# Modulated causal grouped-query attention followed by output projection and LoRA linear layer

A Trainium2 kernel in raw Bass, and a series of changes to it. Each change is traced through the code, then its result is given.

Three blocks run on one core: `modulation` builds shift, scale and gate rows, `attention` computes causal attention with 32 heads over 8 key/value groups, and `linear_half` applies the output projection and the linear layer with its LoRA part. In `attention` every engine walks the same list of steps, once per batch, inside a `Fori` loop for all but the last, and carries out its own part of each step. The lead steps normalize, modulate and project the first chunks; for a batch with a predecessor they are woven into groups 6 and 7 of that predecessor. Three PSUM score slots, a three-place ring of probabilities and single buffers such as `cf` and `cn` are reused throughout. Counting semaphores wrapped in `Signal` order the reuse, with the batch number built into their thresholds.

## The inputs

The reference program's inputs, by name, type and shape:

~~~text
L0_attn_resid: float32 [4, 1024, 1024]
L0_attn_Wq: float32 [1024, 1024]
L0_attn_Wk: float32 [1024, 256]
L0_attn_Wv: float32 [1024, 256]
L0_attn_Wo: float32 [1024, 1024]
L0_ffn_lora_A: float32 [8, 16, 1024]
L0_ffn_lora_B: float32 [8, 1024, 16]
L0_ffn_W: float32 [1024, 1024]
L0_ffn_bias: float32 [1024]
L0_ffn_lora_weights: float32 [8]
L0_c: float32 [4, 1024]
L0_wmod: float32 [1024, 6144]
~~~

## The kernel

This version passes the check below. Parts that the changes do not touch are left out, as marked.

~~~python
from contextlib import ExitStack
import concourse.bass as bass
from concourse import mybir
from concourse.alu_op_type import AluOpType as ALU
import math
import numpy as np
F32 = mybir.dt.float32
F32R = mybir.dt.float32r
BF16 = mybir.dt.bfloat16
ACT = mybir.ActivationFunctionType
AX = mybir.AxisListType
P = 128
B, T, D = 4, 1024, 1024
H, KV, DH = 32, 8, 32
G = H // KV
DC = D // P
TT = T // P
HALF = 512
NMOD = 6
NLORA, RANK = 8, 16
LORA_SCALE = 2.0
EPS = 1e-5
SM_SCALE = 1.0 / math.sqrt(DH)
MASKED = -1e30
MHI, MLO = 3 * DH, 3 * DH + 1
KS = MLO + 1
CHUNKS = [("k", 0), ("k", 1), ("q", 0), ("v", 0), ("v", 1)] + [("q", c) for c in range(1, KV)]
LEAD = 3
FIRST_V = LEAD
OF_GROUP = 4
EXP_UNITS = []
for _hf in range(2):
    for _j in range(4 * _hf + 4):
        _lo = max(HALF * _hf, P * _j)
        _n = HALF * (_hf + 1) - _lo
        for _hs in ([(0, 1), (2, 3)] if _n > 256 else [(0, 1, 2, 3)]):
            EXP_UNITS.append((_hf, _j, _hs, _lo, _n))
NE = len(EXP_UNITS)
RING_UNITS = [u for u in range(NE) if EXP_UNITS[u][1] > 0]
NR = len(RING_UNITS)
FIRST_OF = [min(u for u in range(NE) if EXP_UNITS[u][0] == hf) for hf in range(2)]
LAST_OF = [max(u for u in range(NE) if EXP_UNITS[u][0] == hf) for hf in range(2)]
LAST_FIRST_KEYS = [max(u for u in range(NE) if EXP_UNITS[u][:2] == (hf, 0)) for hf in range(2)]
RING_DONE = [sum(EXP_UNITS[u][0] <= hf for u in RING_UNITS) for hf in range(2)]
MAX_UNITS = []
for _i in range(TT):
    _n = P * (_i + 1)
    for _hs in ([(0, 1, 2, 3)] if _n <= 256 else [(0, 1), (2, 3)] if _n <= 512 else [(0,), (1,), (2,), (3,)]):
        MAX_UNITS.append((_i, _hs, _n))
NM = len(MAX_UNITS)
XB = 4
RING = 3
PS = 3
INV = 4
ST_DMAS = 15
def lead_steps():
    ticks = [[] for _ in range(2 * (NE + 2))]
    ticks[0] += [("mod",)] + [("load_x", t) for t in range(XB)] + [("load", 0)]
    for p in range(TT // 2):
        s = 6 * p
        for i, t in enumerate((2 * p, 2 * p + 1)):
            ticks[s + i].append(("stats", t))
            ticks[s + 3 + i].append(("norm", t))
            ticks[s + 4 + i].append(("turn", t))
            if t + XB < TT:
                ticks[s + 4 + i].append(("load_x", t + XB))
            ticks[s + 4 + i].append(("modulate", t))
            ticks[s + 5 + i].append(("split", t))
        ticks[s + 2].append(("std", p))
        ticks[s + 3].insert(0, ("rstd", p))
    ticks[18] += [("weights", 0), ("load", 1)]
    for c in range(LEAD):
        first = NE + 2 + 6 + 5 * c
        for n in range(2 * DC):
            ticks[first + n // 4].append(("project", c, n // DC, n % DC))
        ticks[first + 3] += [("weights", c + 1), ("load", c + 2)]
        for hf in range(2):
            ticks[first + 2 + 2 * hf] += [("rope", c, hf, 0), ("rope", c, hf, 1)]
    ticks[-1].append(("stack", 0))
    return ticks
def attention_steps(ahead):
    lead = lead_steps()
    steps, maxes = [("weights", FIRST_V + 1), ("load", FIRST_V + 2)], list(range(NM))
    for n in range(6 * DC):
        c, hf, kc = LEAD + n // (2 * DC), n // DC % 2, n % DC
        steps.append(("project", c, hf, kc))
        if n == 2 * DC - 1:
            steps += [("weights", LEAD + 2), ("load", LEAD + 3)]
        if n % 2 and maxes:
            steps.append(("max", 0, maxes.pop(0)))
        if n % DC == 2 and 0 < n // DC <= 4:
            steps.append(("turn_v", n // DC - 1))
        if n == 5 * DC + 2:
            steps += [("rope", LEAD + 2, 0, 0), ("rope", LEAD + 2, 0, 1)]
    steps += [("split_max", 0), ("turn_max", 0), ("weights", LEAD + 3), ("load", LEAD + 4),
              ("rope", LEAD + 2, 1, 0), ("rope", LEAD + 2, 1, 1)]
    steps = [(0, x) for x in steps]
    for g in range(KV):
        c = g + 2 + OF_GROUP
        nxt, proj = g + 1 < KV, c < len(CHUNKS)
        maxes = list(range(NM)) if nxt else []
        steps.append((0, ("start", g)))
        if nxt:
            steps.append((0, ("stack", g + 1)))
        for t in range(NE + 2):
            now = []
            if t < NE:
                now.append(("scores", g, t))
            if t >= 2:
                now.append(("values", g, t - 2))
            if g and t == 1:
                now.append(("sum", g - 1, 1))
            if t == 15:
                now.append(("sum", g, 0))
            if t >= 7:
                for _ in range(2):
                    if maxes:
                        now.append(("max", g + 1, maxes.pop(0)))
            if g and 2 <= t < 6:
                now.append(("invert", g - 1, 1, t - 2))
            if 16 <= t < 20:
                now.append(("invert", g, 0, t - 16))
            if nxt and t == 18:
                assert not maxes
                now.append(("split_max", g + 1))
            if nxt and t == 19:
                now.append(("turn_max", g + 1))
            if proj:
                if 1 <= t < 1 + DC:
                    now.append(("project", c, 0, t - 1))
                if 10 <= t < 10 + DC:
                    now.append(("project", c, 1, t - 10))
                for hf, first in ((0, 9), (1, 18)):
                    if first <= t < first + 2:
                        now.append(("rope", c, hf, t - first))
                if t == 20 and c + 1 < len(CHUNKS):
                    now += [("weights", c + 1)] + ([("load", c + 2)] if c + 2 < len(CHUNKS) else [])
            steps += [(0, x) for x in now]
            if ahead and g >= KV - 2:
                steps += [(1, x) for x in lead[(g - (KV - 2)) * (NE + 2) + t]]
    steps.append((0, ("sum", KV - 1, 1)))
    steps += [(0, ("invert", KV - 1, 1, i)) for i in range(INV)]
    return steps
def score_slots(steps):
    at, users, out = 0, [None] * PS, {}
    for s in steps:
        if s[1][0] in ("max", "scores", "turn_max", "sum", "turn", "turn_v"):
            out[s[1]] = (at % PS, users[at % PS])
            users[at % PS] = s
            at += 1
    return out
LEAD_STEPS = [(0, x) for tick in lead_steps() for x in tick]
STEPS = {ahead: attention_steps(ahead) for ahead in (False, True)}
class Signal:
    def __init__(self, nc, ctx, name, per, step=1):
        self.sem, self.per, self.step = ctx.enter_context(nc.semaphore(name)), per, step
    def at(self, rnd, k):
        rnd, later = rnd if isinstance(rnd, tuple) else (rnd, 0)
        return rnd * (self.per * self.step) + (k + later * self.per) * self.step
def modulation(nc, consts, c_in, wmod_in, modv, mod_cols):
    NB = NMOD * D // HALF
    with ExitStack() as ctx:
        def sb(name, shape, dt=F32):
            return ctx.enter_context(nc.sbuf_tensor(name, shape, dt))
        wm = sb("wm", [P, 8, DC, HALF])
        crow = sb("crow", [B, D])
        erow = sb("erow", [B, D])
        srow = sb("srow", [B, D])
# ... lines 169 to 173 left out
        acc = [ctx.enter_context(nc.psum_tensor(f"acc{i}", [P, HALF], F32)) for i in range(NB // 4)]
        cps = ctx.enter_context(nc.psum_tensor("cps", [P, DC * B], F32))
        tps = [ctx.enter_context(nc.psum_tensor(f"tps{i}", [P, HALF], F32)) for i in range(NB // 4)]
        sem = {n: ctx.enter_context(nc.semaphore(n)) for n in (
            "m_c", "m_exp", "m_one", "m_rec", "m_silu", "m_colp", "m_col", "m_zero", "m_acc",
            "m_row", "m_sgn", "m_sg2", "m_abs", "m_mag", "m_gate", "m_turn", "m_cols", "m_out")}
        loaded = [ctx.enter_context(nc.semaphore(f"m_w{i}")) for i in range(NB)]
        block = ctx.enter_context(nc.Block())
        @block.sync
        def _(sp):
            sp.dma_start(crow[:, :], c_in).then_inc(sem["m_c"], 16)
            for n in range(NB):
                if n >= 8:
                    sp.wait_ge(sem["m_acc"], n // 4 - 1)
                sp.dma_start(wm[:, n % 8], wmod_in[:, n * HALF:(n + 1) * HALF].rearrange(
                    "(k p) n -> p k n", p=P)).then_inc(loaded[n], 16)
            sp.wait_ge(sem["m_row"], NB)
            sp.wait_ge(sem["m_gate"], NB)
            for n in range(NB):
                sp.dma_start(modv[:, n * HALF:(n + 1) * HALF],
                             mrows[32 * (n % 4):32 * (n % 4) + B, n // 4, :]).then_inc(sem["m_out"], 16)
            sp.wait_ge(sem["m_out"], 16 * NB)
        @block.scalar
        def _(act):
            act.wait_ge(sem["m_c"], 16)
            nc.scalar.activation(erow[:, :], crow[:, :], ACT.Exp, scale=-1.0).then_inc(sem["m_exp"], 1)
            act.wait_ge(sem["m_zero"], 1)
            for n in range(NB):
                act.wait_ge(sem["m_acc"], n // 4 + 1)
                q = slice(32 * (n % 4), 32 * (n % 4) + B)
                nc.scalar.copy(mrows[q, n // 4, :], acc[n // 4][q, :]).then_inc(sem["m_row"], 1)
        @block.vector
        def _(dve):
            nc.vector.memset(mrows[:, :, :], 0.0).then_inc(sem["m_zero"], 1)
            dve.wait_ge(sem["m_exp"], 1)
            nc.vector.tensor_scalar(erow[:, :], erow[:, :], 1.0, None, ALU.add).then_inc(sem["m_one"], 1)
            dve.wait_ge(sem["m_one"], 1)
            nc.vector.reciprocal(srow[:, :], erow[:, :]).then_inc(sem["m_rec"], 1)
            dve.wait_ge(sem["m_rec"], 1)
            nc.vector.tensor_tensor(srow[:, :], srow[:, :], crow[:, :], ALU.mult).then_inc(sem["m_silu"], 1)
            dve.wait_ge(sem["m_colp"], 1)
            nc.vector.tensor_copy(scol[:, :, :], cps[:, :].rearrange("p (k b) -> p k b", b=B)).then_inc(sem["m_col"], 1)
            gates = 0
            for n in range(NB):
                part = n // 2
                q = slice(32 * (n % 4), 32 * (n % 4) + B)
                row = mrows[q, n // 4, :]
                dve.wait_ge(sem["m_row"], n + 1)
                if part in (2, 5):
                    gates += 1
                    nc.vector.tensor_scalar(sgn[q, :], row, 0.0, 2.0, ALU.is_ge, ALU.mult).then_inc(sem["m_sgn"], 1)
                    nc.vector.tensor_scalar(mag[q, :], row, -1.0, None, ALU.mult).then_inc(sem["m_abs"], 1)
                    dve.wait_ge(sem["m_sgn"], gates)
                    nc.vector.tensor_scalar(sgn[q, :], sgn[q, :], -1.0, None, ALU.add).then_inc(sem["m_sg2"], 1)
                    dve.wait_ge(sem["m_abs"], gates)
                    nc.vector.scalar_tensor_tensor(out=mag[q, :], in0=mag[q, :], scalar=0.25, in1=row,
                                                   op0=ALU.max, op1=ALU.max).then_inc(sem["m_mag"], 1)
                    dve.wait_ge(sem["m_mag"], gates)
                    dve.wait_ge(sem["m_sg2"], gates)
                    nc.vector.tensor_tensor(row, mag[q, :], sgn[q, :], ALU.mult).then_inc(sem["m_gate"], 1)
                elif part in (1, 4):
                    nc.vector.tensor_scalar(row, row, 1.0, None, ALU.add).then_inc(sem["m_gate"], 1)
                else:
                    nc.vector.tensor_scalar(row, row, 0.0, None, ALU.add).then_inc(sem["m_gate"], 1)
            for part, dst in ((1, 0), (0, 1), (4, 2), (3, 3)):
                for h in range(2):
                    n = 2 * part + h
                    dve.wait_ge(sem["m_turn"], n // 4 + 1)
                    src = tps[n // 4][:, :].rearrange("p (k q b) -> p k q b", k=4, q=4)[:, :, n % 4, 0:B]
                    nc.vector.tensor_copy(mod_cols[:, 4 * h:4 * h + 4, dst, :], src).then_inc(sem["m_cols"], 1)
            dve.wait_ge(sem["m_cols"], 8)
        @block.tensor
        def _(pe):
            pe.wait_ge(sem["m_silu"], 1)
            for k in range(DC):
                last = nc.tensor.transpose(cps[:, k * B:(k + 1) * B], srow[:, k * P:(k + 1) * P], ident[0:B, 0:B])
            last.then_inc(sem["m_colp"], 1)
            pe.wait_ge(sem["m_col"], 1)
            for a in range(NB // 4):
                for q in range(4):
                    pe.wait_ge(loaded[4 * a + q], 16)
                for k in range(DC):
                    for q in range(4):
                        last = nc.tensor.matmul(acc[a][32 * q:32 * q + B, :], scol[:, k, :],
                                                wm[:, (4 * a + q) % 8, k, :], start=(k == 0), stop=(k == DC - 1))
                last.then_inc(sem["m_acc"], 1)
            pe.wait_ge(sem["m_gate"], NB)
            for a in range(NB // 4):
                for k in range(4):
                    last = nc.tensor.transpose(tps[a][:, k * P:(k + 1) * P], mrows[:, a, k * P:(k + 1) * P], ident)
                last.then_inc(sem["m_turn"], 1)
def attention(nc, consts, x_in, wq_in, wk_in, wv_in, mod_cols, rope_in, ctx_out):
    with ExitStack() as ctx:
        def sb(name, shape, dt=F32):
            return ctx.enter_context(nc.sbuf_tensor(name, shape, dt))
# ... lines 269 to 273 left out
        V = sb("v", [P, TT, KV * DH])
# ... lines 275 to 281 left out
        qr = sb("proj_roped", [P, HALF])
        cf = sb("ctx_raw", [P, HALF])
        cn = sb("ctx_norm", [P, HALF])
        negm = sb("neg_max", [P, G, TT])
        mhl = sb("neg_max_hilo", [P, P], F32R)
# ... lines 287 to 293 left out
        identb = sb("ident_bf", [P, P], BF16)
        ident = consts[:, 0:P]
        ones = sb("ones_v", [P, DH])
        xt = [kT[:, i // 2, i % 2, :].bitcast(F32) for i in range(XB)]
        xh = [qT[:, i, :].bitcast(F32) for i in range(2)]
        wB = [qs[:, 1, 0, :].rearrange("p (k n) -> p k n", k=DC), qs[:, 1, 1, :].rearrange("p (k n) -> p k n", k=DC)]
        sc = [ctx.enter_context(nc.psum_tensor(f"scores{i}", [P, 2 * HALF], F32)) for i in range(PS)]
        cps = ctx.enter_context(nc.psum_tensor("ctx_ps", [P, HALF], F32))
        pps = ctx.enter_context(nc.psum_tensor("proj_ps", [P, HALF], F32))
        def sig(name, per, step=1):
            return Signal(nc, ctx, name, per, step)
        NC = len(CHUNKS)
        NRP = 2 * (2 + KV)
        init = ctx.enter_context(nc.semaphore("a_init"))
        init2 = ctx.enter_context(nc.semaphore("a_rope"))
        passed_sp, passed_dve = (ctx.enter_context(nc.semaphore(n)) for n in ("passed_sp", "passed_dve"))
        s_x = [sig(f"x_loaded{i}", TT // XB, 16) for i in range(XB)]
        s_cur = sig("mod_ready", 1)
        s_bn, s_ag = (sig(n, TT) for n in ("bn_stats", "bn_aggr"))
        s_ve, s_sd, s_rs, s_nb = (sig(n, TT // 2) for n in ("var_eps", "std_ready", "rstd_ready", "shift_ready"))
# ... lines 314 to 320 left out
        s_vt, s_ve2 = sig("v_turned", 4), sig("v_ready", 4)
        s_sh, s_rc, s_rm, s_rp, s_rh, s_rl = (sig(n, NRP) for n in (
            "rot_ready", "cos_done", "sin_done", "roped", "rope_hi", "rope_lo"))
        s_st = [sig(f"stack_loaded{i}", KV // 2, 16 * ST_DMAS) for i in range(2)]
        s_p1, s_mx = sig("max_scores", KV * NM), sig("max_taken", KV * NM)
        s_mh, s_ml, s_mt, s_me = (sig(n, KV) for n in ("max_hi", "max_lo", "max_turned", "max_rows"))
        s_mr = [sig(f"max_stacked{i}", KV // 2, 32) for i in range(2)]
        s_p2, s_ex, s_pv = sig("exp_scores", KV * NE), sig("probs_ready", KV * NE), sig("values_done", KV * NE)
        s_ad = sig("probs_added", KV * NR)
        s_sm, s_st2, s_ce, s_cn = (sig(n, 2 * KV) for n in ("sums_ready", "sums_taken", "ctx_taken", "ctx_ready"))
        s_ri = sig("sums_inverted", 2 * KV * INV)
        s_co = sig("ctx_stored", 2 * KV, 16)
        block = ctx.enter_context(nc.Block())
        def chunk_slot(c):
            if c == FIRST_V + 1:
                return wB, None
            return wA, (FIRST_V if c == FIRST_V + 2 else c - 1)
        def rope_index(c, hf):
            kind, n = CHUNKS[c]
            return 2 * n + hf if kind == "k" else 4 + 2 * n + hf
        def ring_place(g, u):
            r = NR * g + RING_UNITS.index(u)
            before = r - RING
            return r % RING, (None if before < 0 else (before // NR, RING_UNITS[before % NR])), r
        def probs(g, u):
            hf, j, hs, lo, n = EXP_UNITS[u]
            if j == 0:
                return acc[:, hf, hs[0]:hs[-1] + 1, :]
            v = ring[:, ring_place(g, u)[0], :]
            if n > 256:
                return v.rearrange("p (h n) -> p h n", h=2)[:, :, 0:n]
            return v[:, 0:G * n].rearrange("p (h n) -> p h n", h=G)
        def of_batch(ap, r):
            b, later = r
            part = ap[b + later:b + later + 1] if isinstance(b, int) else ap[later:][bass.ds(b, 1)]
            return part.rearrange("a p n -> (a p) n") if len(ap.shape) == 3 else part
        def wait_slot(pe, b, step, slots):
            if slots[step][1] is None:
                pe.wait_ge(s_hm.sem, s_hm.at(b, TT))
                return
            later, before = slots[step][1]
            r = (b, later)
            if before[0] == "max":
                pe.wait_ge(s_mx.sem, s_mx.at(r, NM * before[1] + before[2] + 1))
            elif before[0] == "scores":
                pe.wait_ge(s_ex.sem, s_ex.at(r, NE * before[1] + before[2] + 1))
            elif before[0] == "turn_max":
                pe.wait_ge(s_me.sem, s_me.at(r, before[1] + 1))
            elif before[0] == "turn_v":
                pe.wait_ge(s_ve2.sem, s_ve2.at(r, before[1] + 1))
            elif before[0] == "turn":
                pe.wait_ge(s_hm.sem, s_hm.at(r, before[1] + 1))
            else:
                pe.wait_ge(s_st2.sem, s_st2.at(r, 2 * before[1] + before[2] + 1))
        def batch_end(eng, b):
            for s, k in ((s_pv, KV * NE), (s_sm, 2 * KV), (s_ex, KV * NE), (s_cn, 2 * KV), (s_ad, KV * NR),
                         (s_co, 2 * KV))[:6 if eng is not nc.sync else 5]:
                eng.wait_ge(s.sem, s.at(b, k))
        @block.sync
        def _(sp):
            def load_x(r, ahead, t):
                if t >= XB:
                    sp.wait_ge(s_ht.sem, s_ht.at(r, t - XB + 1))
                elif ahead and t == 0:
                    sp.wait_ge(s_st[1].sem, s_st[1].at(r, 0))
                sp.wait_ge(init2, 16)
                sp.dma_start(xt[t % XB], of_batch(x_in[:, t * P:(t + 1) * P, :], r)).then_inc(s_x[t % XB].sem, 16)
            def load_weights(r, ahead, c):
                if c or ahead:
                    sp.wait_ge(s_wl.sem, s_wl.at(r, c))
                    sp.wait_ge(s_wh.sem, s_wh.at(r, c))
                kind, n = CHUNKS[c]
                w = {"q": wq_in, "k": wk_in, "v": wv_in}[kind]
                sp.dma_start(wf[:, :, :], w[:, n * P:(n + 1) * P].rearrange("(k p) n -> p k n", p=P)
                             ).then_inc(s_w.sem, 16)
            def stack(r, ahead, g):
                s = g % 2
                if g >= 2:
                    sp.wait_ge(s_p2.sem, s_p2.at(r, NE * (g - 1))).then_inc(passed_sp, 1)
                elif g == 0 and ahead:
                    sp.wait_ge(s_p2.sem, s_p2.at(r, -NE)).then_inc(passed_sp, 1)
                sp.wait_ge(s_rl.sem, s_rl.at(r, 4 + 2 * g + 2))
                for row, part in enumerate((0, 0, 1)):
# ... lines 404 to 410 left out
            def store(r, g, hf):
                sp.wait_ge(s_cn.sem, s_cn.at(r, 2 * g + hf + 1))
                sp.wait_ge(init2, 16)
                sp.dma_start(of_batch(ctx_out[:, g, :, hf * HALF:(hf + 1) * HALF], r),
                             cn[:, :]).then_inc(s_co.sem, 16)
            def walk(b, steps):
                for ahead, step in steps:
                    r = (b, ahead)
                    if step[0] == "load_x":
                        load_x(r, ahead, step[1])
                    elif step[0] == "load":
                        load_weights(r, ahead, step[1])
                    elif step[0] == "stack":
                        stack(r, ahead, step[1])
                    elif step[0] == "turn_max":
                        g = step[1]
                        sp.wait_ge(s_me.sem, s_me.at(r, g + 1))
                        for i in range(2):
                            sp.dma_start(qs[MHI + i:MHI + i + 1, g % 2, :, :].rearrange(
                                "a h (i n) -> a (h i) n", n=P).bitcast(F32),
                                         mrow[G * TT * i:G * TT * (i + 1), :].bitcast(F32)).then_inc(s_mr[g % 2].sem, 16)
                    elif step[0] == "invert" and step[3] == INV - 1:
                        store(r, step[1], step[2])
            sp.dma_start(rope[:, :, :], rope_in).then_inc(init2, 16)
            sp.wait_ge(init2, 16)
            walk(0, LEAD_STEPS)
            with sp.Fori(0, B - 1) as b:
                walk(b, STEPS[True])
                batch_end(sp, b)
                sp.wait_ge(s_co.sem, s_co.at(b, 2 * KV)).then_inc(passed_sp, 1)
            walk(B - 1, STEPS[False])
            batch_end(sp, B - 1)
            sp.wait_ge(s_co.sem, s_co.at(B - 1, 2 * KV))
        @block.scalar
        def _(act):
            nc.scalar.copy(identb[:, :], consts[:, 0:P]).then_inc(init, 1)
            nc.scalar.copy(maskS[:, :], consts[:, P:2 * P]).then_inc(init, 1)
            for h in range(G):
                nc.scalar.copy(maskT[:, h, :], consts[:, 2 * P:3 * P]).then_inc(init, 1)
            def split(r, ahead, t):
                act.wait_ge(s_hf.sem, s_hf.at(r, t + 1))
                if ahead and t == 0:
# ... lines 453 to 455 left out
            def w_hi(r, ahead, c):
                act.wait_ge(s_w.sem, s_w.at(r, c + 1))
                slot, before = chunk_slot(c)
                if before is not None and (before >= 0 or ahead):
                    act.wait_ge(s_pj.sem, s_pj.at(r, 2 * before + 2))
                nc.scalar.activation(slot[0], wf[:, :, :], ACT.Copy).then_inc(s_wh.sem, 1)
            def take(r, ahead, c, hf):
                e = 2 * c + hf
                act.wait_ge(s_pj.sem, s_pj.at(r, e + 1))
                if e:
                    c0, h0 = (e - 1) // 2, (e - 1) % 2
                    if CHUNKS[c0][0] == "v":
                        act.wait_ge(s_vt.sem, s_vt.at(r, 2 * CHUNKS[c0][1] + h0 + 1))
                    else:
                        act.wait_ge(s_sh.sem, s_sh.at(r, rope_index(c0, h0) + 1))
                elif ahead:
                    act.wait_ge(s_sh.sem, s_sh.at(r, 0))
                nc.scalar.copy(qf[:, :], pps[:, :]).then_inc(s_pe.sem, 1)
            def rope_hi(r, c, hf):
                kind, n = CHUNKS[c]
                act.wait_ge(s_rp.sem, s_rp.at(r, rope_index(c, hf) + 1))
                if kind == "q" and n:
# ... lines 478 to 480 left out
            def walk(b, steps):
                slots = score_slots(steps)
                for ahead, step in steps:
# ... lines 484 to 487 left out
                    elif step[0] == "norm":
                        t = step[1]
                        act.wait_ge(s_nb.sem, s_nb.at(r, t // 2 + 1))
                        nc.scalar.activation(xt[t % XB], xt[t % XB], ACT.Identity, scale=sd[:, t % 2, 2:3],
                                             bias=sd[:, t % 2, 3:4]).then_inc(s_xh.sem, 1)
                    elif step[0] == "split":
                        split(r, ahead, step[1])
                    elif step[0] == "weights":
                        w_hi(r, ahead, step[1])
                    elif step[0] == "turn_v":
# ... lines 498 to 502 left out
                    elif step[0] == "scores":
                        _, g, u = step
                        hf, j, hs, lo, n = EXP_UNITS[u]
                        act.wait_ge(s_p2.sem, s_p2.at(b, NE * g + u + 1))
                        if j == 0:
                            if g:
                                act.wait_ge(s_sm.sem, s_sm.at(b, 2 * (g - 1) + hf + 1))
                        else:
                            _, before, place = ring_place(g, u)
                            if before:
                                act.wait_ge(s_pv.sem, s_pv.at(b, NE * before[0] + before[1] + 1))
                                act.wait_ge(s_ad.sem, s_ad.at(b, place - RING + 1))
                        src = sc[slots[step][0]]
                        src = (src[:, :].rearrange("p (h n) -> p h n", h=2)[:, :, 0:n] if n > 256
                               else src[:, 0:G * n].rearrange("p (h n) -> p h n", h=G))
                        nc.scalar.activation(probs(g, u), src, ACT.Exp, scale=SM_SCALE).then_inc(s_ex.sem, 1)
                    elif step[0] == "project" and step[3] == DC - 1:
                        take(r, ahead, step[1], step[2])
                    elif step[0] == "rope" and step[3] == 1:
                        rope_hi(r, step[1], step[2])
                    elif step[0] == "sum":
                        _, g, hf = step
                        e = 2 * g + hf
                        act.wait_ge(s_sm.sem, s_sm.at(b, e + 1))
                        if e:
                            act.wait_ge(s_co.sem, s_co.at(b, e))
                        nc.scalar.copy(cn[:, :], sc[slots[step][0]][:, 0:HALF]).then_inc(s_st2.sem, 1)
                    elif step[0] == "turn_max":
                        g = step[1]
                        act.wait_ge(s_mt.sem, s_mt.at(b, g + 1))
                        if g:
                            act.wait_ge(s_mr[(g - 1) % 2].sem, s_mr[(g - 1) % 2].at(b, (g - 1) // 2 + 1))
                        nc.scalar.activation(mrow[:, :], sc[slots[step][0]][0:2 * G * TT, 0:P], ACT.Copy
                                             ).then_inc(s_me.sem, 1)
                    elif step[0] == "values" and step[2] in LAST_OF:
                        _, g, u = step
                        e = 2 * g + LAST_OF.index(u)
                        act.wait_ge(s_pv.sem, s_pv.at(b, NE * g + u + 1))
                        if e:
                            act.wait_ge(s_cn.sem, s_cn.at(b, e))
                        nc.scalar.copy(cf[:, :], cps[:, :]).then_inc(s_ce.sem, 1)
            walk(0, LEAD_STEPS)
            with act.Fori(0, B - 1) as b:
                walk(b, STEPS[True])
                batch_end(act, b)
            walk(B - 1, STEPS[False])
            batch_end(act, B - 1)
        @block.vector
        def _(dve):
            nc.vector.memset(ones[:, :], 1.0).then_inc(init, 1)
            nc.vector.memset(mhl[:, :].bitcast(F32), 0.0).then_inc(init, 1)
            def modulate(r, t, slots):
                dve.wait_ge(s_ht.sem, s_ht.at(r, t + 1))
                if t >= 2:
                    dve.wait_ge(s_hh.sem, s_hh.at(r, t - 1))
                    dve.wait_ge(s_hl.sem, s_hl.at(r, t - 1))
                to = xh[t % 2].rearrange("p (k n) -> p k n", k=DC)
                nc.vector.tensor_tensor(to, sc[slots[("turn", t)][0]][:, :].rearrange("p (k n) -> p k n", k=DC),
                                        cur[:, :, 0:1].broadcast_to([P, DC, P]), ALU.mult).then_inc(s_hm.sem, 1)
                dve.wait_ge(s_hm.sem, s_hm.at(r, t + 1))
                nc.vector.tensor_tensor(to, to, cur[:, :, 1:2].broadcast_to([P, DC, P]), ALU.add).then_inc(s_hf.sem, 1)
            def rotate(r, ahead, c, hf, part):
                n = rope_index(c, hf)
                cols = slice(hf * HALF, (hf + 1) * HALF)
                if part == 0:
# ... lines 568 to 571 left out
                    nc.vector.stream_shuffle(rot[:, :], qf[:, :], list(range(DH // 2, DH)) + list(range(DH // 2))
                                             ).then_inc(s_sh.sem, 1)
                else:
                    dve.wait_ge(s_sh.sem, s_sh.at(r, n + 1))
                    nc.vector.tensor_tensor(rot[:, :], rot[:, :], rope[:, 1, cols], ALU.mult).then_inc(s_rm.sem, 1)
# ... lines 577 to 579 left out
            def walk(b, steps):
                slots = score_slots(steps)
                for ahead, step in steps:
                    r = (b, ahead)
                    if step[0] == "mod":
                        now = (mod_cols[:, :, 0:2, b + ahead:b + ahead + 1] if isinstance(b, int)
                               else mod_cols[:, :, 0:2, ahead:][:, :, :, bass.ds(b, 1)])
                        nc.vector.tensor_copy(cur[:, :, :], now.rearrange("p k c a -> p k (c a)")).then_inc(s_cur.sem, 1)
                        dve.wait_ge(s_cur.sem, s_cur.at(r, 1))
                    elif step[0] == "stats":
# ... lines 590 to 638 left out
                    elif step[0] == "invert":
                        _, g, hf, i = step
                        e = 2 * g + hf
                        if i == 0:
                            dve.wait_ge(s_st2.sem, s_st2.at(b, e + 1))
                        c = cn[:, i * HALF // INV:(i + 1) * HALF // INV]
                        nc.vector.reciprocal(c, c).then_inc(s_ri.sem, 1)
                        if i == INV - 1:
                            dve.wait_ge(s_ri.sem, s_ri.at(b, INV * (e + 1)))
                            dve.wait_ge(s_ce.sem, s_ce.at(b, e + 1))
                            nc.vector.tensor_tensor(cn[:, :], cf[:, :], cn[:, :], ALU.mult).then_inc(s_cn.sem, 1)
            dve.wait_ge(init2, 16)
            walk(0, LEAD_STEPS)
# ... lines 652 to 657 left out
        def _(pool):
            nc.gpsimd.memset(ks[MHI:MHI + DH, :, :].bitcast(F32), 1.0).then_inc(init, 1)
            def walk(b, steps):
                for ahead, step in steps:
                    r = (b, ahead)
                    if step[0] == "split":
                        t = step[1]
                        pool.wait_ge(s_hh.sem, s_hh.at(r, t + 1))
                        where = (slice(None), slice(None), slice(t * P, (t + 1) * P))
                        nc.gpsimd.tensor_tensor(hT[1][where], xh[t % 2].rearrange("p (k n) -> p k n", k=DC),
                                                hT[0][where].bitcast(F32), ALU.subtract).then_inc(s_hl.sem, 1)
                    elif step[0] == "weights":
                        slot, _ = chunk_slot(step[1])
                        pool.wait_ge(s_wh.sem, s_wh.at(r, step[1] + 1))
                        nc.gpsimd.tensor_tensor(slot[1], wf[:, :, :], slot[0].bitcast(F32), ALU.subtract
                                                ).then_inc(s_wl.sem, 1)
                    elif step[0] == "rope" and step[3] == 1:
                        _, c, hf, _ = step
                        kind, n = CHUNKS[c]
                        pool.wait_ge(s_rh.sem, s_rh.at(r, rope_index(c, hf) + 1))
                        hi, lo = (qT[:, 0, :], qT[:, 1, :]) if kind == "q" else (kT[:, 0, n, :], kT[:, 1, n, :])
                        cols = slice(hf * HALF, (hf + 1) * HALF)
                        nc.gpsimd.tensor_tensor(lo[:, cols], qr[:, :], hi[:, cols].bitcast(F32), ALU.subtract
                                                ).then_inc(s_rl.sem, 1)
                    elif step[0] == "scores" and EXP_UNITS[step[2]][1]:
                        _, g, u = step
                        hf, j, hs, lo, n = EXP_UNITS[u]
                        place = ring_place(g, u)[2]
                        pool.wait_ge(s_ex.sem, s_ex.at(b, NE * g + u + 1))
                        pool.wait_ge(s_pv.sem, s_pv.at(b, NE * g + LAST_FIRST_KEYS[hf] + 1))
                        if place:
                            pool.wait_ge(s_ad.sem, s_ad.at(b, place))
                        a = acc[:, hf, hs[0]:hs[-1] + 1, lo - hf * HALF:HALF]
                        nc.gpsimd.tensor_tensor(a, a, probs(g, u), ALU.add).then_inc(s_ad.sem, 1)
            walk(0, LEAD_STEPS)
            with pool.Fori(0, B - 1) as b:
                walk(b, STEPS[True])
                batch_end(pool, b)
            walk(B - 1, STEPS[False])
            batch_end(pool, B - 1)
        @block.tensor
        def _(pe):
            pe.wait_ge(init, 9)
            def project(r, ahead, c, hf, kc):
                slot, _ = chunk_slot(c)
                e = 2 * c + hf
# ... lines 704 to 750 left out
            def values(b, g, u):
                hf, j, hs, lo, n = EXP_UNITS[u]
                pe.wait_ge(s_ex.sem, s_ex.at(b, NE * g + u + 1))
                if u == 0 and g == 0:
                    pe.wait_ge(s_ve2.sem, s_ve2.at(b, 4))
                if u == FIRST_OF[hf] and 2 * g + hf:
                    pe.wait_ge(s_ce.sem, s_ce.at(b, 2 * g + hf))
                p = probs(g, u)
                for a, h in enumerate(hs):
                    last = nc.tensor.matmul(cps[DH * h:DH * (h + 1), lo - hf * HALF:HALF],
                                            V[:, j, g * DH:(g + 1) * DH], p[:, a, :],
                                            start=(j == 0), stop=(j == 4 * hf + 3))
                last.then_inc(s_pv.sem, 1)
            def walk(b, steps):
                slots = score_slots(steps)
                for ahead, step in steps:
# ... lines 767 to 798 left out
                    elif step[0] == "sum":
                        _, g, hf = step
                        pe.wait_ge(s_ad.sem, s_ad.at(b, NR * g + RING_DONE[hf]))
                        wait_slot(pe, b, step, slots)
                        for h in range(G):
                            last = nc.tensor.matmul(sc[slots[step][0]][DH * h:DH * (h + 1), 0:HALF], ones[:, :],
                                                    acc[:, hf, h, :], start=True, stop=True)
                        last.then_inc(s_sm.sem, 1)
            walk(0, LEAD_STEPS)
            with pe.Fori(0, B - 1) as b:
# ... lines 809 to 812 left out
def linear_half(nc, consts, x_in, wo_in, w_in, bias_in, la_in, lb_in, lw_in, modv, mod_cols, ctx_in, out):
    NT = B * TT
    x_t = x_in.rearrange("b (t p) d -> (b t) p d", p=P)
    out_t = out.rearrange("b (t p) d -> (b t) p d", p=P)
    XR = 4
    with ExitStack() as ctx:
        def sb(name, shape, dt=F32):
            return ctx.enter_context(nc.sbuf_tensor(name, shape, dt))
# ... lines 821 to 835 left out
        po = [ctx.enter_context(nc.psum_tensor(f"po{i}", [P, HALF], F32)) for i in range(2)]
        pf = [ctx.enter_context(nc.psum_tensor(f"pf{i}", [P, HALF], F32)) for i in range(2)]
        pt = [ctx.enter_context(nc.psum_tensor(f"pt{i}", [P, HALF], F32)) for i in range(2)]
        pw = [ctx.enter_context(nc.psum_tensor(f"pw{i}", [P, HALF], F32)) for i in range(2)]
        xh = xm
        def sig(name, per, step=1):
            return Signal(nc, ctx, name, per, step)
        passed_dve = ctx.enter_context(nc.semaphore("passed_dve2"))
        p_ld = [ctx.enter_context(nc.semaphore(f"prep_loaded{i}")) for i in range(XR)]
        p_lora = ctx.enter_context(nc.semaphore("prep_lora"))
        p_coef, p_bc, p_bt, p_btc, p_hi, p_lo, p_w = (ctx.enter_context(nc.semaphore(n)) for n in (
# ... lines 847 to 859 left out
        def prep_slot(n):
            return n % XR, n - XR
        def steps(eng, tile, prologue):
            prologue()
            with eng.Fori(0, B - 1) as b:
# ... lines 865 to 869 left out
        def _(sp):
            def load_x(i, slot, rnd):
                sp.wait_ge(p_ld[0], 16)
                sp.dma_start(xr[slot][:, :], x_t[bass.ds(i, 1)].rearrange("a p d -> (a p) d")).then_inc(s_x[slot].sem, 16)
# ... lines 874 to 926 left out
        def _(act):
            def ctx_hi(i, slot):
                act.wait_ge(s_c.sem, s_c.at(i, 1))
                nc.scalar.activation(cs[slot][0][:, :, :], cf[:, :, :], ACT.Copy).then_inc(s_ch.sem, 1)
            def normalize(i, slot):
                act.wait_ge(s_ve.sem, s_ve.at(i, 1))
# ... lines 933 to 967 left out
        def _(dve):
            def set_mod(b):
                nc.vector.tensor_copy(cur[:, :, :], mod_cols[:, :, 2:4, bass.ds(b, 1)].rearrange(
                    "p k c a -> p k (c a)")).then_inc(s_cur.sem, 1)
                dve.wait_ge(s_cur.sem, s_cur.at(b, 1))
            def residual(i, slot, b, first):
                if first:
                    dve.wait_ge(s_ga.sem, s_ga.at(b, 1))
# ... lines 976 to 1041 left out
        def _(pool):
            def ctx_lo(i, slot):
                pool.wait_ge(s_ch.sem, s_ch.at(i, 1))
                nc.gpsimd.tensor_tensor(cs[slot][1][:, :, :], cf[:, :, :], cs[slot][0][:, :, :].bitcast(F32),
                                        ALU.subtract).then_inc(s_cl.sem, 1)
            def set_gbias(b):
                pool.wait_ge(s_gb.sem, s_gb.at(b, 1))
                nc.gpsimd.tensor_tensor(gbias[:, :], gbias[:, :], gb[:, :], ALU.mult).then_inc(s_gm.sem, 1)
                pool.wait_ge(s_gm.sem, s_gm.at(b, 1))
            def prologue():
                ctx_lo(0, 0)
                ctx_lo(1, 1)
            def tile(i, b, t, last):
                for h in range(2):
                    v = xm[:, h * HALF:(h + 1) * HALF].rearrange("p (k n) -> p k n", k=4)
                    pool.wait_ge(s_hm.sem, s_hm.at(i, h + 1))
                    nc.gpsimd.tensor_tensor(v, v, cur[:, 4 * h:4 * h + 4, 1:2].broadcast_to([P, 4, P]), ALU.add
                                            ).then_inc(s_hf.sem, 1)
                for h in range(2):
                    pool.wait_ge(s_hh.sem, s_hh.at(i, h + 1))
                    nc.gpsimd.tensor_tensor(hs[1][:, 4 * h:4 * h + 4, :],
                                            xh[:, h * HALF:(h + 1) * HALF].rearrange("p (k n) -> p k n", k=4),
                                            hs[0][:, 4 * h:4 * h + 4, :].bitcast(F32), ALU.subtract).then_inc(s_hl.sem, 1)
                if t == 0:
                    set_gbias(b)
                pool.wait_ge(s_xh.sem, s_xh.at(i, 1))
                nc.gpsimd.tensor_tensor(xr[t % XR][:, :], xr[t % XR][:, :], gbias[:, :], ALU.add).then_inc(s_gx.sem, 1)
                if not (last and t + 2 >= TT):
                    ctx_lo(i + 2, t % 2)
            steps(pool, tile, prologue)
# ... lines 1072 to 1119 left out
def build(nc, x, wq, wk, wv, wo, la, lb, w, bias, lw, c, wmod, const, rope, out):
    modv = nc.dram_tensor("modv", [B, NMOD * D], F32).ap()
    ctx_t = nc.dram_tensor("ctx_t", [B, KV, P, T], F32).ap()
    with ExitStack() as ctx:
        consts = ctx.enter_context(nc.sbuf_tensor("consts", [P, 3 * P], F32))
        mod_cols = ctx.enter_context(nc.sbuf_tensor("mod_cols", [P, DC, 4, B], F32))
        s_k = ctx.enter_context(nc.semaphore("consts_loaded"))
        with nc.Block() as block:
            @block.sync
            def _(sp):
                sp.dma_start(consts[:, :], const).then_inc(s_k, 16)
                sp.wait_ge(s_k, 16)
# ... lines 1132 to 1154 left out
_INS = ["L0_attn_resid", "L0_attn_Wq", "L0_attn_Wk", "L0_attn_Wv", "L0_attn_Wo", "L0_ffn_lora_A", "L0_ffn_lora_B",
        "L0_ffn_W", "L0_ffn_bias", "L0_ffn_lora_weights", "L0_c", "L0_wmod"]
def kernel(**inputs):
# ... lines 1158 to 1163 left out
    args = [nc.dram_tensor(n, a.shape, mybir.dt.from_np(a.dtype), kind="ExternalInput").ap() for n, a in arrays.items()]
    args.append(nc.dram_tensor("out", (B, T, D), F32, kind="ExternalOutput").ap())
# ... lines 1166 to 1169 left out
~~~

## The check

Each version is built for the chip and then run in the instruction-level simulator with its race detector on. The run must end, and the outputs must be finite and agree with the reference within bounds. A version can fail by a data race (a PSUM bank conflict among them), a semaphore race, a deadlock, NaN or inf, wrong values, a read of memory that it has not written, or a refusal by the build. The simulator fills memory that was never written with NaN and refuses most reads of bytes that still belong to an earlier tile.

## Change 1, to the kernel above

~~~diff
--- before.py
+++ after.py
@@ -57,7 +57,7 @@
     ticks = [[] for _ in range(2 * (NE + 2))]
     ticks[0] += [("mod",)] + [("load_x", t) for t in range(XB)] + [("load", 0)]
     for p in range(TT // 2):
-        s = 6 * p
+        s = 6 + 5 * p
         for i, t in enumerate((2 * p, 2 * p + 1)):
             ticks[s + i].append(("stats", t))
             ticks[s + 3 + i].append(("norm", t))
@@ -68,9 +68,9 @@
             ticks[s + 5 + i].append(("split", t))
         ticks[s + 2].append(("std", p))
         ticks[s + 3].insert(0, ("rstd", p))
-    ticks[18] += [("weights", 0), ("load", 1)]
+    ticks[20] += [("weights", 0), ("load", 1)]
     for c in range(LEAD):
-        first = NE + 2 + 6 + 5 * c
+        first = NE + 2 + 7 + 5 * c
         for n in range(2 * DC):
             ticks[first + n // 4].append(("project", c, n // DC, n % DC))
         ticks[first + 3] += [("weights", c + 1), ("load", c + 2)]
@@ -152,11 +152,11 @@
 LEAD_STEPS = [(0, x) for tick in lead_steps() for x in tick]
 STEPS = {ahead: attention_steps(ahead) for ahead in (False, True)}
 class Signal:
-    def __init__(self, nc, ctx, name, per, step=1):
-        self.sem, self.per, self.step = ctx.enter_context(nc.semaphore(name)), per, step
+    def __init__(self, nc, ctx, name, per, step=1, start=0):
+        self.sem, self.per, self.step, self.start = ctx.enter_context(nc.semaphore(name)), per, step, start
     def at(self, rnd, k):
         rnd, later = rnd if isinstance(rnd, tuple) else (rnd, 0)
-        return rnd * (self.per * self.step) + (k + later * self.per) * self.step
+        return rnd * (self.per * self.step) + (k + later * self.per) * self.step + self.start
 def modulation(nc, consts, c_in, wmod_in, modv, mod_cols):
     NB = NMOD * D // HALF
     with ExitStack() as ctx:
@@ -300,8 +300,8 @@
         sc = [ctx.enter_context(nc.psum_tensor(f"scores{i}", [P, 2 * HALF], F32)) for i in range(PS)]
         cps = ctx.enter_context(nc.psum_tensor("ctx_ps", [P, HALF], F32))
         pps = ctx.enter_context(nc.psum_tensor("proj_ps", [P, HALF], F32))
-        def sig(name, per, step=1):
-            return Signal(nc, ctx, name, per, step)
+        def sig(name, per, step=1, start=0):
+            return Signal(nc, ctx, name, per, step, start)
         NC = len(CHUNKS)
         NRP = 2 * (2 + KV)
         init = ctx.enter_context(nc.semaphore("a_init"))
@@ -327,9 +327,10 @@
         s_mr = [sig(f"max_stacked{i}", KV // 2, 32) for i in range(2)]
         s_p2, s_ex, s_pv = sig("exp_scores", KV * NE), sig("probs_ready", KV * NE), sig("values_done", KV * NE)
         s_ad = sig("probs_added", KV * NR)
-        s_sm, s_st2, s_ce, s_cn = (sig(n, 2 * KV) for n in ("sums_ready", "sums_taken", "ctx_taken", "ctx_ready"))
+        s_sm, s_st2, s_ce = (sig(n, 2 * KV) for n in ("sums_ready", "sums_taken", "ctx_taken"))
+        s_cn = sig("ctx_ready", 2 * KV, start=1)
         s_ri = sig("sums_inverted", 2 * KV * INV)
-        s_co = sig("ctx_stored", 2 * KV, 16)
+        s_co = sig("ctx_stored", 2 * KV, 16, start=16)
         block = ctx.enter_context(nc.Block())
         def chunk_slot(c):
             if c == FIRST_V + 1:
@@ -373,9 +374,11 @@
             else:
                 pe.wait_ge(s_st2.sem, s_st2.at(r, 2 * before[1] + before[2] + 1))
         def batch_end(eng, b):
-            for s, k in ((s_pv, KV * NE), (s_sm, 2 * KV), (s_ex, KV * NE), (s_cn, 2 * KV), (s_ad, KV * NR),
-                         (s_co, 2 * KV))[:6 if eng is not nc.sync else 5]:
+            for s, k in ((s_pv, KV * NE), (s_sm, 2 * KV), (s_ex, KV * NE), (s_ad, KV * NR), (s_ce, 2 * KV)):
                 eng.wait_ge(s.sem, s.at(b, k))
+            wait = eng.wait_ge(s_st2.sem, s_st2.at(b, 2 * KV))
+            if eng is nc.sync:
+                wait.then_inc(passed_sp, 1)
         @block.sync
         def _(sp):
             def load_x(r, ahead, t):
@@ -437,7 +440,6 @@
             with sp.Fori(0, B - 1) as b:
                 walk(b, STEPS[True])
                 batch_end(sp, b)
-                sp.wait_ge(s_co.sem, s_co.at(b, 2 * KV)).then_inc(passed_sp, 1)
             walk(B - 1, STEPS[False])
             batch_end(sp, B - 1)
             sp.wait_ge(s_co.sem, s_co.at(B - 1, 2 * KV))
@@ -524,8 +526,7 @@
                         _, g, hf = step
                         e = 2 * g + hf
                         act.wait_ge(s_sm.sem, s_sm.at(b, e + 1))
-                        if e:
-                            act.wait_ge(s_co.sem, s_co.at(b, e))
+                        act.wait_ge(s_co.sem, s_co.at(b, e))
                         nc.scalar.copy(cn[:, :], sc[slots[step][0]][:, 0:HALF]).then_inc(s_st2.sem, 1)
                     elif step[0] == "turn_max":
                         g = step[1]
@@ -538,8 +539,7 @@
                         _, g, u = step
                         e = 2 * g + LAST_OF.index(u)
                         act.wait_ge(s_pv.sem, s_pv.at(b, NE * g + u + 1))
-                        if e:
-                            act.wait_ge(s_cn.sem, s_cn.at(b, e))
+                        act.wait_ge(s_cn.sem, s_cn.at(b, e))
                         nc.scalar.copy(cf[:, :], cps[:, :]).then_inc(s_ce.sem, 1)
             walk(0, LEAD_STEPS)
             with act.Fori(0, B - 1) as b:
@@ -550,6 +550,8 @@
         @block.vector
         def _(dve):
             nc.vector.memset(ones[:, :], 1.0).then_inc(init, 1)
+            nc.vector.memset(cf[:, :], 0.0).then_inc(s_cn.sem, 1)
+            nc.vector.memset(cn[:, :], 0.0).then_inc(s_co.sem, 16)
             nc.vector.memset(mhl[:, :].bitcast(F32), 0.0).then_inc(init, 1)
             def modulate(r, t, slots):
                 dve.wait_ge(s_ht.sem, s_ht.at(r, t + 1))
~~~

The change respaces the lead steps, drops the `s_cn` and `s_co` waits from `batch_end`, and starts those semaphores at offsets raised by vector memsets of `cf` and `cn`. Two things are to be checked: whether the scalar engine's waits at `e` = 0 protect `cf` and `cn` across batches, and whether the respaced lead steps keep every `xt`, `xh` and `sd` reuse ordered.

The scalar copy into `cf` waits for `s_cn.at(b, e)`, and `s_cn` is raised by the vector product that reads `cf`. With 16 per batch and `start=1`, `s_cn.at(b, 0)` is 16b + 1: the `cf` memset plus every earlier product. `s_co.at(b, 0)` is 256b + 16: the `cn` memset's 16 plus 16 for each earlier store. Each copy into `cn` waits for the store before it, so one store is in flight and the count cannot pass early. At b = 0 the memsets alone meet both thresholds; later no unread `cf` or `cn` is overwritten.

`load_x` waits for `s_ht.at(r, t - XB + 1)`, the `turn` that last read that `xt`. `modulate` waits for `s_hh` and `s_hl` at t - 1, the `split` that last read that `xh`. For `sd`, tick s + 5 holds `modulate` of tile 2p + 1 before `stats` of 2p + 2. That `modulate` waits for `s_ht` at 2p + 2, and `turn` consumes what `norm` wrote, so both `norm` reads are over. All three reuses stay ordered, and each `turn` still shares its tick with its `modulate`, so no `max` stands between them.

Verdict: it passes the check.

Result: the version passed the check.

## Change 2, on top of change 1

~~~diff
--- before.py
+++ after.py
@@ -113,17 +113,17 @@
             if t == 15:
                 now.append(("sum", g, 0))
             if t >= 7:
-                for _ in range(2):
+                for _ in range(2 + t % 2):
                     if maxes:
                         now.append(("max", g + 1, maxes.pop(0)))
             if g and 2 <= t < 6:
                 now.append(("invert", g - 1, 1, t - 2))
             if 16 <= t < 20:
                 now.append(("invert", g, 0, t - 16))
-            if nxt and t == 18:
+            if nxt and t == 16:
                 assert not maxes
                 now.append(("split_max", g + 1))
-            if nxt and t == 19:
+            if nxt and t == 17:
                 now.append(("turn_max", g + 1))
             if proj:
                 if 1 <= t < 1 + DC:
@@ -440,6 +440,7 @@
             with sp.Fori(0, B - 1) as b:
                 walk(b, STEPS[True])
                 batch_end(sp, b)
+                sp.wait_ge(s_co.sem, s_co.at(b, 2 * KV)).then_inc(passed_sp, 1)
             walk(B - 1, STEPS[False])
             batch_end(sp, B - 1)
             sp.wait_ge(s_co.sem, s_co.at(B - 1, 2 * KV))
@@ -526,7 +527,8 @@
                         _, g, hf = step
                         e = 2 * g + hf
                         act.wait_ge(s_sm.sem, s_sm.at(b, e + 1))
-                        act.wait_ge(s_co.sem, s_co.at(b, e))
+                        if e:
+                            act.wait_ge(s_co.sem, s_co.at(b, e))
                         nc.scalar.copy(cn[:, :], sc[slots[step][0]][:, 0:HALF]).then_inc(s_st2.sem, 1)
                     elif step[0] == "turn_max":
                         g = step[1]
~~~

The change packs the `max` steps into fewer ticks, restores the sync engine's batch-end `s_co` wait, and skips the scalar engine's `s_co` wait at `e` = 0. Two things are to be checked: whether every `max` step is issued before `split_max` at tick 16, and whether the previous batch's last store has read `cn` before the first `sum` copy overwrites it.

`MAX_UNITS` has 1 + 1 + 2 + 2 + 16 = 22 entries. From tick 7, `range(2 + t % 2)` issues 3, 2, 3, 2, 3, 2, 3, 2, which makes 20 after tick 14, and tick 15 takes the last 2. `split_max` in tick 16 meets an empty list, so `assert not maxes` holds, and `turn_max` follows in tick 17.

After its walk the sync engine waits for `s_co.at(b, 2 * KV)`, 256b + 272: the memset's 16 and every store through batch b. Its first action in the next walk is `("load", FIRST_V + 2)`, chunk 5. The scalar engine's `w_hi` for chunk 5 waits for `s_w.at(r, c + 1)`, that very load, and stands before group 0 in the list. The Trainium skill's page "PSUM — Partial Sum Buffer" calls the ScalarE queue strict FIFO, so the first `sum` copy comes after it. The last store has then finished reading `cn`, although `e` = 0 has no `s_co` wait. In batch 0 only the memset touched `cn`, ahead of every `modulate` in the vector engine's FIFO queue.

Verdict: it passes the check.

Result: the version passed the check.

## Change 3, to the kernel above

~~~diff
--- before.py
+++ after.py
@@ -64,8 +64,8 @@
             ticks[s + 4 + i].append(("turn", t))
             if t + XB < TT:
                 ticks[s + 4 + i].append(("load_x", t + XB))
-            ticks[s + 4 + i].append(("modulate", t))
-            ticks[s + 5 + i].append(("split", t))
+            ticks[s + 5 + i].append(("modulate", t))
+            ticks[s + 6 + i].append(("split", t))
         ticks[s + 2].append(("std", p))
         ticks[s + 3].insert(0, ("rstd", p))
     ticks[18] += [("weights", 0), ("load", 1)]
~~~

The change moves each lead `modulate` and `split` step one tick later, while `turn` stays where it was. Two things are to be checked: whether each `sc` slot filled by `turn` can be released through `s_hm` before the tensor engine needs it for a step the vector engine walks earlier, and whether `xh` reuse and the first `project` stay ordered after `split`.

`turn` takes an `sc` slot and `modulate` frees it through `s_hm`; with `PS` = 3 the third later user waits. In group 6 the lead ticks are appended after `now`, and ticks 7 to 17 carry `scores` and two `max` steps each. Tile 2 has s = 6: `turn` in tick 10, `modulate` now in tick 11. Between them stand `scores` 11, `max` 8 and `max` 9, and `max` 9 gets the slot of that `turn`. Tiles 0 and 1 escape, since ticks 5 and 6 hold no `max`.

In the first batch `wait_slot` asks for `s_hm.at((0, 1), 3)` = 11, where 8 + 2 = 10 have come. The eleventh is `modulate` of tile 2, behind `max` 9 in the vector engine's walk. That engine reduces the score tiles and needs count 154 + 10 = 164 of `s_p1`, which the tensor engine cannot produce before `s_hm` is 11. Each waits for the other.

`xh` stays guarded by `s_hh` and `s_hl`, and the last `split`, tick 25, precedes `project` in tick 28, but group 6 never ends.

Verdict: it deadlocks.

Result: the version deadlocked.

~~~text
DeadlockException: Deadlock detected!
simulate(): machine quiescent with 12 timeline(s) still parked — deadlock:
  Core 0: PE waits for DVE, DVE waits for PE.
  The program has branches, so an instruction said to be still to come may never run.
  Core 0: PE is stuck at I-11291 (Matmult, kernel.py:746): h_scaled (Sem148) is 10 and must be >= 11. DVE I-5065 (TensorTensor, kernel.py:560) adds 1 on each pass of its loop, and DVE is stuck in that loop at I-5135; 7 more instructions would add to it.
  Core 0: DVE is stuck at I-5135 (TensorReduce, kernel.py:625): max_scores (Sem167) is 163 and must be >= 164. PE I-8199 (Matmult, kernel.py:748) adds 1 on each pass of its loop, and PE is stuck in that loop at I-11291; 351 more instructions would add to it.
[cut]
~~~

## Change 4, on top of change 2

~~~diff
--- before.py
+++ after.py
@@ -68,9 +68,9 @@
             ticks[s + 5 + i].append(("split", t))
         ticks[s + 2].append(("std", p))
         ticks[s + 3].insert(0, ("rstd", p))
-    ticks[20] += [("weights", 0), ("load", 1)]
+    ticks[18] += [("weights", 0), ("load", 1)]
     for c in range(LEAD):
-        first = NE + 2 + 7 + 5 * c
+        first = NE + 2 + 6 + 5 * c
         for n in range(2 * DC):
             ticks[first + n // 4].append(("project", c, n // DC, n % DC))
         ticks[first + 3] += [("weights", c + 1), ("load", c + 2)]
@@ -440,7 +440,6 @@
             with sp.Fori(0, B - 1) as b:
                 walk(b, STEPS[True])
                 batch_end(sp, b)
-                sp.wait_ge(s_co.sem, s_co.at(b, 2 * KV)).then_inc(passed_sp, 1)
             walk(B - 1, STEPS[False])
             batch_end(sp, B - 1)
             sp.wait_ge(s_co.sem, s_co.at(B - 1, 2 * KV))
@@ -527,8 +526,7 @@
                         _, g, hf = step
                         e = 2 * g + hf
                         act.wait_ge(s_sm.sem, s_sm.at(b, e + 1))
-                        if e:
-                            act.wait_ge(s_co.sem, s_co.at(b, e))
+                        act.wait_ge(s_co.sem, s_co.at(b, e))
                         nc.scalar.copy(cn[:, :], sc[slots[step][0]][:, 0:HALF]).then_inc(s_st2.sem, 1)
                     elif step[0] == "turn_max":
                         g = step[1]
~~~

The change moves the lead weight preparation two ticks and the lead projections one tick earlier, removes the sync engine's extra `s_co` wait, and makes the scalar engine's `s_co` wait unconditional. Two things are to be checked: whether the first lead `project` reads `hT` only after the last `split`, and whether `s_co.at(b, 0)` is reachable and protects `cn` at each batch start.

With s = 6 + 5p the last pair starts at 21, so `split` of tile 7 is in tick 27. The first `project` moves from tick 29 to tick 28, which held no lead step, so `turn`, `split` and `project` keep their order in the list. Semaphore counts follow that order, not ticks, and `split` 7 needs nothing from tick 28 on. `weights` 0 in tick 18 waits for load 0 of tick 0 and, ahead, for `s_pj.at(r, 0)`: the 24 halves of the current batch, which end in group 5. Thus the lead block neither overtakes `hT` nor stalls.

`s_co.at(b, 0)` is 256b + 16. In batch 0 the `cn` memset supplies the 16. Afterwards the 256b are 16 stores of 16 for each earlier batch. The previous batch's last store is issued before the sync engine's `batch_end` and depends only on that batch, so the scalar wait is reachable. Every copy into `cn` waits for the preceding store, so one store is in flight and the full count means that `cn` has been read.

Verdict: it passes the check.

Result: the version passed the check.

## Change 5, to the kernel above

~~~diff
--- before.py
+++ after.py
@@ -64,8 +64,8 @@
             ticks[s + 4 + i].append(("turn", t))
             if t + XB < TT:
                 ticks[s + 4 + i].append(("load_x", t + XB))
-            ticks[s + 4 + i].append(("modulate", t))
-            ticks[s + 5 + i].append(("split", t))
+            ticks[s + 5 + i].append(("modulate", t))
+            ticks[s + 6 + i].append(("split", t))
         ticks[s + 2].append(("std", p))
         ticks[s + 3].insert(0, ("rstd", p))
     ticks[18] += [("weights", 0), ("load", 1)]
@@ -112,7 +112,7 @@
                 now.append(("sum", g - 1, 1))
             if t == 15:
                 now.append(("sum", g, 0))
-            if t >= 7:
+            if t >= 5:
                 for _ in range(2):
                     if maxes:
                         now.append(("max", g + 1, maxes.pop(0)))
@@ -120,20 +120,20 @@
                 now.append(("invert", g - 1, 1, t - 2))
             if 16 <= t < 20:
                 now.append(("invert", g, 0, t - 16))
-            if nxt and t == 18:
+            if nxt and t == 16:
                 assert not maxes
                 now.append(("split_max", g + 1))
-            if nxt and t == 19:
+            if nxt and t == 18:
                 now.append(("turn_max", g + 1))
             if proj:
-                if 1 <= t < 1 + DC:
-                    now.append(("project", c, 0, t - 1))
-                if 10 <= t < 10 + DC:
-                    now.append(("project", c, 1, t - 10))
-                for hf, first in ((0, 9), (1, 18)):
+                if 2 <= t < 2 + DC:
+                    now.append(("project", c, 0, t - 2))
+                if 11 <= t < 11 + DC:
+                    now.append(("project", c, 1, t - 11))
+                for hf, first in ((0, 10), (1, 19)):
                     if first <= t < first + 2:
                         now.append(("rope", c, hf, t - first))
-                if t == 20 and c + 1 < len(CHUNKS):
+                if t == 19 and c + 1 < len(CHUNKS):
                     now += [("weights", c + 1)] + ([("load", c + 2)] if c + 2 < len(CHUNKS) else [])
             steps += [(0, x) for x in now]
             if ahead and g >= KV - 2:
~~~

The change delays lead `modulate` and `split` by a tick, starts `max` steps at tick 5, and shifts `split_max`, `turn_max`, `project`, `rope` and `weights`. Two things are to be checked: whether the `wA` and `wf` reuse at tick 19 follows their last readers, and whether `wait_slot` never waits on an `s_hm` increment the vector engine issues after a `max` that needs that slot.

In group g the chunk is c = g + 6. Its second half's `project` fills ticks 11 to 18, and `weights` for c + 1 stands in tick 19. `w_hi` has `before` = c and waits for `s_pj.at(r, 2 * before + 2)`, both halves of chunk c, before it writes `wA`. `load` of c + 2 waits for `s_wl` and `s_wh` at c + 2, the two readers of `wf`. Tick 19 is ordered.

In group 6, tile 0 of the next batch has `turn` in tick 4 and `modulate` in tick 5, after that tick's `now`. Tick 5 issues `scores` 5, `max` 0 and `max` 1. With `PS` = 3, `max` 1 gets the slot of that `turn`, and `wait_slot` asks for `s_hm.at((0, 1), 1)` = 9 in the first batch, where 8 have come.

The ninth is `modulate` of tile 0, behind `max` 1 in the vector engine's walk. The vector engine waits there for count 156 of `s_p1`; the tensor engine cannot give it before `s_hm` is 9. The circle is closed. `turn` 1 meets the same clash in tick 6, behind this one.

Verdict: it deadlocks.

Result: the version deadlocked.

~~~text
DeadlockException: Deadlock detected!
simulate(): machine quiescent with 24 timeline(s) still parked — deadlock:
  core 0 I-11155: parked on DeviceAcquire { device: Engine { engine: PE, component: WAIT_STAGE }, role: OTHER, parts: DeviceParts { mask: 65535, mode: 0 } }
  core 0 I-11155: parked on SemWait { wait: SyncWait { sync_type: semaphore, id: 148, ant_name: Some("h_scaled"), wait_mode: sem_ge_reg, wait_value: None, wait_reg: Some("PE_tmp_11122") }, receive_overhead_ns: 29 }
  core 0 I-11156: parked on DeviceAcquire { device: Engine { engine: PE, component: WAIT_STAGE }, role: OTHER, parts: DeviceParts { mask: 65535, mode: 0 } }
  core 0 I-11157: parked on DeviceAcquire { device: Engine { engine: PE, component: WAIT_STAGE }, role: OTHER, parts: DeviceParts { mask: 65535, mode: 0 } }
[cut]
~~~

## Change 6, on top of change 2

~~~diff
--- before.py
+++ after.py
@@ -440,7 +440,6 @@
             with sp.Fori(0, B - 1) as b:
                 walk(b, STEPS[True])
                 batch_end(sp, b)
-                sp.wait_ge(s_co.sem, s_co.at(b, 2 * KV)).then_inc(passed_sp, 1)
             walk(B - 1, STEPS[False])
             batch_end(sp, B - 1)
             sp.wait_ge(s_co.sem, s_co.at(B - 1, 2 * KV))
@@ -527,8 +526,7 @@
                         _, g, hf = step
                         e = 2 * g + hf
                         act.wait_ge(s_sm.sem, s_sm.at(b, e + 1))
-                        if e:
-                            act.wait_ge(s_co.sem, s_co.at(b, e))
+                        act.wait_ge(s_co.sem, s_co.at(b, e))
                         nc.scalar.copy(cn[:, :], sc[slots[step][0]][:, 0:HALF]).then_inc(s_st2.sem, 1)
                     elif step[0] == "turn_max":
                         g = step[1]
~~~

The change removes the sync engine's extra batch-end `s_co` wait and makes the scalar engine wait on `s_co` before every `sum` copy. Two things are to be checked: whether `s_co.at(b, 0)` is reached in the first batch and means the previous batch's last store in later ones, and whether `passed_sp` and the waits left in `batch_end` suffice at the loop boundary.

`s_co.at(b, 0)` is 256b + 16. In batch 0 the `cn` memset supplies the 16. Later the 256b are the 16 stores of each earlier batch, 16 apiece. A store follows a product, which follows a copy into `cn` that waited for the store before, so one store is in flight and the full count means the last has landed. The sync engine issues that store before its `batch_end`, after `s_cn.at(b, 2 * KV)`, and everything it needs belongs to its own batch. The wait is reachable and protects `cn`.

`batch_end` keeps six waits. `s_sm` covers `acc`, which group 0 overwrites without a wait of its own; `s_pv` and `s_ad` cover the ring; `s_ce` covers `cps`; `s_ex` and `s_st2` cover the score slots. The copy into `cf` waits for `s_cn.at(b, 0)`, 16b + 1, itself. On the sync engine the `s_st2` wait still raises `passed_sp` once per batch. Each of these buffers has its own count, so the loop needs no store wait there.

Verdict: it passes the check.

Result: the version passed the check.

## Change 7, on top of change 2

~~~diff
--- before.py
+++ after.py
@@ -57,7 +57,7 @@
     ticks = [[] for _ in range(2 * (NE + 2))]
     ticks[0] += [("mod",)] + [("load_x", t) for t in range(XB)] + [("load", 0)]
     for p in range(TT // 2):
-        s = 6 + 5 * p
+        s = 6 * p
         for i, t in enumerate((2 * p, 2 * p + 1)):
             ticks[s + i].append(("stats", t))
             ticks[s + 3 + i].append(("norm", t))
@@ -440,7 +440,6 @@
             with sp.Fori(0, B - 1) as b:
                 walk(b, STEPS[True])
                 batch_end(sp, b)
-                sp.wait_ge(s_co.sem, s_co.at(b, 2 * KV)).then_inc(passed_sp, 1)
             walk(B - 1, STEPS[False])
             batch_end(sp, B - 1)
             sp.wait_ge(s_co.sem, s_co.at(B - 1, 2 * KV))
@@ -527,8 +526,7 @@
                         _, g, hf = step
                         e = 2 * g + hf
                         act.wait_ge(s_sm.sem, s_sm.at(b, e + 1))
-                        if e:
-                            act.wait_ge(s_co.sem, s_co.at(b, e))
+                        act.wait_ge(s_co.sem, s_co.at(b, e))
                         nc.scalar.copy(cn[:, :], sc[slots[step][0]][:, 0:HALF]).then_inc(s_st2.sem, 1)
                     elif step[0] == "turn_max":
                         g = step[1]
~~~

The change returns the lead normalization to six-tick spacing from tick 0, removes the sync engine's extra `s_co` wait, and makes the scalar engine's `s_co` wait unconditional. Two things are to be checked: whether lead `turn` and `modulate` steps can share the `sc` slots with up to three `max` steps per tick, and whether `s_co.at(b, 0)` protects `cn` across batches.

`modulate` is appended to the same tick as its `turn`, with at most `load_x`, which takes no slot, between. With s = 6p the turns in group 6 fall in ticks 4, 5, 10, 11, 16 and 17, and `max` steps fill 7 to 15. Tick 11 is the fullest: `scores` 11, `max` 10, 11 and 12, then `turn` 3. `max` 11 gets the slot of `turn` 2 and waits for `s_hm.at((b, 1), 3)` = 8b + 11; the vector engine walked `modulate` 2 in tick 10, before `max` 10. `turn` 3 gets the slot of `max` 10, freed by `s_mx` earlier in that tick. `turn` 5 follows `turn` 4, `scores` 17 and `turn_max`; `modulate` 4 is in tick 16. Every release precedes its need.

`s_co.at(b, 0)` is 256b + 16: the `cn` memset's 16, then 16 stores of 16 per earlier batch. Each copy into `cn` waits for the previous store, so one is in flight and the count is exact. The last store needs only its own batch, so the first `sum` copy waits for it and gets past.

Verdict: it passes the check.

Result: the version passed the check.

## Change 8, to the kernel above

~~~diff
--- before.py
+++ after.py
@@ -112,7 +112,7 @@
                 now.append(("sum", g - 1, 1))
             if t == 15:
                 now.append(("sum", g, 0))
-            if t >= 7:
+            if t >= 5:
                 for _ in range(2):
                     if maxes:
                         now.append(("max", g + 1, maxes.pop(0)))
@@ -120,20 +120,20 @@
                 now.append(("invert", g - 1, 1, t - 2))
             if 16 <= t < 20:
                 now.append(("invert", g, 0, t - 16))
-            if nxt and t == 18:
+            if nxt and t == 16:
                 assert not maxes
                 now.append(("split_max", g + 1))
-            if nxt and t == 19:
+            if nxt and t == 18:
                 now.append(("turn_max", g + 1))
             if proj:
-                if 1 <= t < 1 + DC:
-                    now.append(("project", c, 0, t - 1))
-                if 10 <= t < 10 + DC:
-                    now.append(("project", c, 1, t - 10))
-                for hf, first in ((0, 9), (1, 18)):
+                if 2 <= t < 2 + DC:
+                    now.append(("project", c, 0, t - 2))
+                if 11 <= t < 11 + DC:
+                    now.append(("project", c, 1, t - 11))
+                for hf, first in ((0, 10), (1, 19)):
                     if first <= t < first + 2:
                         now.append(("rope", c, hf, t - first))
-                if t == 20 and c + 1 < len(CHUNKS):
+                if t == 19 and c + 1 < len(CHUNKS):
                     now += [("weights", c + 1)] + ([("load", c + 2)] if c + 2 < len(CHUNKS) else [])
             steps += [(0, x) for x in now]
             if ahead and g >= KV - 2:
~~~

The change starts the `max` steps at tick 5, moves `split_max`, `turn_max` and `weights` earlier, and moves `project` and `rope` one tick later. Two things are to be checked: whether the weight slots and `wf` are rewritten at tick 19 only after their last readers, and whether the new order of `sc` slot users lets every `wait_slot` be satisfied without a cycle.

In group g the chunk is c = g + 6; its second half's `project` ends in tick 18, and `weights` for c + 1 stands in tick 19. `w_hi` waits for `s_pj.at(r, 2 * before + 2)` with `before` = c, so both halves have read `wA`. GpSimd writes `slot[1]` after `s_wh`, hence after the same wait. `load` of c + 2 waits for `s_wl` and `s_wh` at c + 2, the two readers of `wf`. Nothing is rewritten early.

Ticks 5 to 15 issue all 22 `max` steps, so `split_max` in tick 16 passes its assert. Slots of `scores`, `max`, `sum` and `turn_max` are freed within their own step, by `s_ex`, `s_mx`, `s_st2` and `s_me`. A `turn` slot is freed by `modulate`, in the same tick. In group 6, `turn` 0 and `modulate` 0 are in tick 4, and `max` 1 of tick 5 takes that slot at 8b + 9 of `s_hm`. `turn` 2 and `modulate` 2 are in tick 10, and `max` 13 of tick 11 waits for 8b + 11. The vector engine walks each `modulate` before that `max`, so no circle closes.

Verdict: it passes the check.

Result: the version passed the check.
